# A change to a kernel

A Trainium2 kernel in raw Bass. Each change is traced through the code before it is run; then its result is given, and at the end why.

## The inputs

From the reference program:

~~~python
kernel_name = 'mk_conv_preact_d2_conv_nhwc64_r2_232b6f'
~~~

The reference program's inputs, by name, type and shape:

~~~text
x: float32 [8, 128, 128, 32]
L0_conv_w15: float32 [5, 5, 96, 32]
L0_conv_b15: float32 [32]
L0_conv_w25: float32 [5, 5, 32, 32]
L0_conv_b25: float32 [32]
L0_conv_w13: float32 [3, 3, 96, 32]
L0_conv_b13: float32 [32]
L0_conv_w23: float32 [3, 3, 32, 32]
L0_conv_b23: float32 [32]
L0_conv_w12: float32 [2, 2, 96, 32]
L0_conv_b12: float32 [32]
L0_conv_w22: float32 [2, 2, 32, 32]
L0_conv_b22: float32 [32]
L0_conv_wd1: float32 [3, 3, 32, 32]
L0_conv_bd1: float32 [32]
L0_conv_wd2: float32 [3, 3, 32, 32]
L0_conv_bd2: float32 [32]
L0_conv_wd3: float32 [3, 3, 32, 32]
L0_conv_bd3: float32 [32]
L0_conv_wca: float32 [1, 1, 32, 96]
L0_conv_bca: float32 [96]
L0_conv_wcb: float32 [3, 3, 128, 32]
L0_conv_bcb: float32 [32]
L0_conv_bn_gamma: float32 [32]
L0_conv_bn_beta: float32 [32]
L0_conv_bn_mean: float32 [32]
L0_conv_bn_var: float32 [32]
L0_conv_whf: float32 [1, 1, 96, 32]
L0_conv_bhf: float32 [32]
L1_conv_codebook: float32 [512, 32]
~~~

## The kernel

This version passes the check below. Parts that the changes do not touch are left out, as marked.

~~~python
import numpy as np
import concourse.bass as bass
from concourse import mybir
from concourse.alu_op_type import AluOpType as ALU
from contextlib import ExitStack
ACT = mybir.ActivationFunctionType
F32 = mybir.dt.float32
BF16 = mybir.dt.bfloat16
U32 = mybir.dt.uint32
P = 128
IMAGES, HEIGHT, WIDTH, CH = 8, 128, 128, 32
CODES = 512
ROWS = HEIGHT // 2
COLS = WIDTH // 2
BLK = 4
JN = COLS // BLK
PAD = 2
RP = ROWS + 2 * PAD
HALF = JN // 2
MAP = JN * ROWS
XCHUNKS = 8
CW = WIDTH // XCHUNKS * CH
QUADS = 2 * JN
LEAK = 0.3
PRIMED = 1
GN_EPS, BN_EPS = 1e-5, 1e-3
LL, HL, LH, HH = range(4)
BANDS = (LH, HL, HH)
CONVS = {
# ... lines 30 to 42 left out
ONE_BY_ONE = ("wca", "whf")
# ... lines 44 to 53 left out
SLOTS, FIRST = weight_slots()
NW = FIRST["end"]
ORDER = ["w15", "w13", "w25", "w12", "w23", "w22", "wd1", "wd2", "wd3"]
GROUP = {}
# ... lines 58 to 66 left out
NG = len(GROUP)
RING = 4
assert NG % RING == 0
COL = {n: i for i, n in enumerate(["b15", "b13", "b12", "b25", "b23", "b22", "bd1", "bd2", "bd3", "bca0", "bca1",
                                   "bca2", "bcb", "bn_gamma", "bn_beta", "bn_mean", "bn_var", "bhf"])}
def make_plan():
    plan = []
# ... lines 74 to 81 left out
        for half in range(2):
            plan.append(("mm", "wca", half, m, 0, 0))
    lead = 34
    steps = [("mean2",), ("var2",), ("bias2",)]
    steps += [x for q in range(QUADS) for x in ([("ychunk", q // 4)] if q % 4 == 0 else []) + [("quad", q)]]
    at = {}
    gap = (len(plan) - 12 - lead - 10) / QUADS
    at[lead] = steps[0:1]
    at[lead + 4] = steps[1:2]
    at[lead + 8] = steps[2:3]
    rest = steps[3:]
    for q in range(QUADS):
        k = 2 if q % 4 == 0 else 1
        at.setdefault(int(lead + 12 + gap * q), []).extend(rest[:k])
        rest = rest[k:]
    out = []
    for i, x in enumerate(plan):
        out += at.get(i, [])
# ... lines 100 to 120 left out
PLAN = make_plan()
MAKER = {"w25": "w15", "w23": "w13", "w22": "w12", "wd2": "wd1", "wd3": "wd2", "wca": "wd3"}
LEAKY = ORDER
HAS_EDGE = ["w15", "w13", "w12", "wd1", "wd2"]
def last_products():
    seen = {}
    for i, x in enumerate(PLAN):
        if x[0] == "mm":
            key = ("wca", x[3], x[2]) if x[1] == "wca" else (x[1], x[2])
            seen.setdefault(key, []).append(i)
    return {k: (v[0], v[-1]) for k, v in seen.items()}
SPAN = last_products()
MAP_DONE = [max(j for j in range(i) if PLAN[j][0] == "mm") for i, x in enumerate(PLAN) if x[0] == "cbmap"][:3]
EDGES = ((slice(0, P // 2), slice(1, JN), slice(0, JN - 1)),
         (slice(P // 2, P), slice(0, JN - 1), slice(1, JN)))
def wait(eng, sem, value):
    if not isinstance(value, int) or value > 0:
        eng.wait_ge(sem, value)
def wait_apart(eng, sem, value, passed):
    wait(eng, sem, value)
    eng.sem_inc(passed, 1)
def conv_vq_kernel(nc, x, weights, params, codes4, codebook, ident, group_mean, part_mask, out):
    ctx = ExitStack()
    with ctx:
        def sb(name, shape, dt=F32):
            return ctx.enter_context(nc.sbuf_tensor(name, shape, dt))
        def sem(name):
            return ctx.enter_context(nc.semaphore(name))
        w_sb = sb("w_sb", [P, NW, P])
        prm = sb("prm", [P, len(COL)])
        idn = sb("idn", [P, P])
        gmean = sb("gmean", [P, P])
        pmask = sb("pmask", [P, 4])
        cb4 = sb("cb4", [P, CODES])
        cbsq = sb("cbsq", [CH, CODES])
        cbs = sb("cbs", [P, CODES])
        negones = sb("negones", [CH, P])
        negmean = sb("negmean", [CH, P])
        ones3 = sb("ones3", [P, P], BF16)
        bparts = sb("bparts", [P, CODES], BF16)
        btmp = sb("btmp", [P, CODES], BF16)
        brest = sb("brest", [P, CODES])
        xnat = sb("xnat", [P, 2, CW])
        xord = sb("xord", [P, 2, CW])
        xt = sb("xt", [P, 2, 2, 2, 2, ROWS])
        sd = sb("sd", [P, 2, 2, 2, ROWS])
        bands = [sb(f"bands{i}", [P, 2, JN, 2, ROWS]) for i in range(2)]
        hf = [[sb(f"hf{m}{k}", [P, JN, RP]) for k in range(2)] for m in range(3)]
        lln = [sb(f"lln{k}", [P, JN, RP]) for k in range(2)]
        ha = [sb(f"ha{k}", [P, JN, RP]) for k in range(2)]
        hb = [sb(f"hb{k}", [P, JN, RP]) for k in range(2)]
        br = [sb(f"br{m}", [P, JN, ROWS]) for m in range(3)]
        wtmp = sb("wtmp", [P, 2, JN // 4, 2, ROWS])
        z = sb("z", [P, 2, HALF, ROWS])
        ync = sb("ync", [P, 2, CW])
        vqc = sb("vqc", [P, 2, CW])
        idx = sb("idx", [P, 2, 16, 8], U32)
        top8 = sb("top8", [P, 4, 8])
# ... lines 179 to 181 left out
        mall = [sb(f"mall{i}", [P, 1]) for i in range(2)]
# ... lines 183 to 189 left out
        scale2 = sb("scale2", [P, 1])
# ... lines 191 to 199 left out
        ring = [ctx.enter_context(nc.psum_tensor(f"ring{i}", [P, HALF, ROWS], F32)) for i in range(RING)]
        score = [ctx.enter_context(nc.psum_tensor(f"score{i}", [P, CODES], F32)) for i in range(4)]
# ... lines 202 to 204 left out
        s_init = sem("s_init")
# ... lines 206 to 210 left out
        s_agg = [sem(f"s_agg{i}") for i in range(2)]
# ... lines 212 to 228 left out
        s_neg = sem("s_neg")
        s_cbs = sem("s_cbs")
        s_bias = sem("s_bias")
        s_parts = sem("s_parts")
        s_quad = sem("s_quad")
        s_idx = sem("s_idx")
        s_yT = sem("s_yT")
        s_yev = sem("s_yev")
        s_gather = [sem(f"s_gather{i}") for i in range(2)]
# ... lines 238 to 240 left out
        s_bnv = sem("s_bnv")
        s_bnr = sem("s_bnr")
        s_bn = sem("s_bn")
        s_passed = [sem(f"s_passed{i}") for i in range(2)]
        s_top = sem("s_top")
        s_d0, s_dn, s_dc, s_dq = (sem(n) for n in ("s_d0", "s_dn", "s_dc", "s_dq"))
        LEAKY_TILE = {"w15": ha, "w13": hb, "w12": ha, "wd1": ha, "wd2": hb, "wd3": ha}
# ... lines 248 to 250 left out
        def rounds(eng, body):
            body(0, 0, True, False, True)
            with eng.Fori(0, (IMAGES - 2) // 2) as i:
                body(2 * i + 1, 1, True, True, True)
                body(2 * i + 2, 0, True, True, True)
            body(IMAGES - 1, 1, True, True, False)
            body(IMAGES, 0, False, True, False)
        def own(tile, half, rows=slice(PAD, PAD + ROWS)):
            return tile[:, half * HALF:(half + 1) * HALF, rows]
        def raw(par, slot):
            return bands[par][:, slot // 2, :, slot % 2, :]
        @block.sync
        def _(sp):
            def load(b, k):
                wait(sp, s_xord, XCHUNKS * b + k - 1)
                for e in range(2):
                    sp.dma_start(xnat[e * ROWS:(e + 1) * ROWS, k % 2, :],
                                 xv[b, e, :, k * CW:(k + 1) * CW] if isinstance(b, int) else
                                 xv[bass.ds(b, 1), e, :, k * CW:(k + 1) * CW].rearrange("b i n -> (b i) n")
                                 ).then_inc(s_x[k % 2], 16)
            def store(v, c):
                sp.wait_ge(s_add, PRIMED + XCHUNKS * v + c + 1)
                for e in range(2):
                    sp.dma_start(ov[v, e, :, c * CW:(c + 1) * CW] if isinstance(v, int) else
                                 ov[bass.ds(v, 1), e, :, c * CW:(c + 1) * CW].rearrange("b i n -> (b i) n"),
                                 vqc[e * ROWS:(e + 1) * ROWS, c % 2, :]).then_inc(s_store[c % 2], 16)
            for dst, src in ((idn, ident), (gmean, group_mean), (prm, params), (cb4, codes4), (pmask, part_mask)):
                sp.dma_start(dst[:, :], src[:, :]).then_inc(s_const, 16)
            for k in range(XCHUNKS):
                load(0, k)
            def body(b, par, conv, quant, nxt):
                if nxt:
                    for k in range(2):
                        load(b + 1, k)
                if quant:
                    for c in range(XCHUNKS - 1):
                        store(b - 1, c)
                if nxt:
                    for k in range(2, XCHUNKS):
                        load(b + 1, k)
                if quant:
                    store(b - 1, XCHUNKS - 1)
            rounds(sp, body)
            for i in range(2):
                sp.wait_ge(s_store[i], PRIMED + 32 * (XCHUNKS // 2) * IMAGES)
        @block.tensor
        def _(pe):
            def transpose4(dst, src, last):
                for n in range(4):
                    t = nc.tensor.transpose(dst[:, n * P:(n + 1) * P], src(n), idn[:, :])
                t.then_inc(last, 1)
            def xchunk(b, k):
                pe.wait_ge(s_xord, XCHUNKS * b + k + 1)
                if k == 0:
                    wait(pe, s_veps[0], b)
                if k >= 4:
                    pe.wait_ge(s_xev, XCHUNKS * b + k - 3)
                else:
                    wait(pe, s_idx, 4 * QUADS * (b - 1))
                transpose4(score[k % 4], lambda n: xord[:, k % 2, n * P:(n + 1) * P], s_xT)
            def combine(which, src, col, ready, n, done):
                pe.wait_ge(ready, n + 1)
                nc.tensor.matmul(score[col][:, 0:1], gmean[:, :], src, start=True, stop=True).then_inc(done, 1)
            def mean(which, n):
                if which == 0:
                    pe.wait_ge(s_xev, XCHUNKS * (n + 1))
                combine(which, mv[which][:, 0:1], 0, s_agg[which], n, s_mean[which])
            def var(which, n):
                combine(which, vsum[which][:, :], 1, s_dev[which], n, s_var[which])
            def bias2(v):
                pe.wait_ge(s_neg, v + 1)
                pe.wait_ge(s_cbs, v + 1)
                nc.tensor.matmul(score[2][:, :], negmean[:, :], cbs[0:CH, :], start=True, stop=False)
                nc.tensor.matmul(score[2][:, :], negones[:, :], cbsq[:, :], start=False, stop=True)\
                    .then_inc(s_bias, 1)
            def yview(par, wp, j):
                return bands[par][:, wp, j].rearrange("p e i -> p (e i)")
            def ychunk(v, par, c):
                if c:
                    pe.wait_ge(s_idx, 4 * QUADS * v + 16 * c - 3)
                else:
                    pe.wait_ge(s_parts, v + 1)
                transpose4(score[0], lambda n: yview(par, n % 2, 2 * c + n // 2), s_yT)
            def quad(v, par, q):
                if q:
                    pe.wait_ge(s_idx, 4 * QUADS * v + 4 * q)
                if q % 4 == 0:
                    pe.wait_ge(s_yev, XCHUNKS * v + q // 4 + 1)
                j, wp = q // 2, q % 2
                for g in range(4):
                    lo = 32 * g
                    nc.tensor.matmul(score[g][:, :], ones3[lo:lo + 3, :], bparts[lo:lo + 3, :],
                                     start=True, stop=False)
                for g in range(4):
                    lo = 32 * g
                    t = nc.tensor.matmul(score[g][:, :], yview(par, wp, j)[lo:lo + 32, :],
                                         cbs[lo:lo + 32, :], start=False, stop=True)
                t.then_inc(s_quad, 1)
            def sources(n, m):
                if n in ("w15", "w13", "w12"):
                    return hf[m]
                if n == "wcb":
                    return lln if m == 0 else hf[m - 1]
                if n == "whf":
                    return hf[m]
                return {"w25": ha, "w23": hb, "w22": ha, "wd1": hb, "wd2": ha, "wd3": hb, "wca": ha}[n]
            def inputs_ready(b, n, half, m, kind, new):
                if n == "w15" and half == 0:
                    pe.wait_ge(s_hfw, 6 * b + (m + 1 if kind == 0 else m + 4))
                elif n in MAKER and m == 0:
                    if kind == 0:
                        pe.wait_ge(s_leaky, len(LEAKY) * 2 * b + GROUP[MAKER[n], half] + 1)
                    elif half == 0:
                        pe.wait_ge(s_edge, len(HAS_EDGE) * b + HAS_EDGE.index(MAKER[n]) + 1)
# ... lines 365 to 399 left out
            def body(b, par, conv, quant, nxt):
                seen, v = set(), b - 1
                for i, step in enumerate(PLAN):
                    what = step[0]
                    if what == "mm" and conv:
                        product(i, b, *step[1:], seen)
                    elif quant and what == "mean2":
                        mean(1, v)
                    elif quant and what == "var2":
                        var(1, v)
                    elif quant and what == "bias2":
                        bias2(v)
                    elif quant and what == "ychunk":
                        ychunk(v, 1 - par, step[1])
                    elif quant and what == "quad":
                        quad(v, 1 - par, step[1])
                    elif nxt and what == "xchunk":
                        xchunk(b + 1, step[1])
                    elif nxt and what == "mean1":
                        mean(0, b + 1)
                    elif nxt and what == "var1":
                        var(0, b + 1)
            pe.wait_ge(s_const, 16 * 5)
            pe.wait_ge(s_init, 1)
            for k in range(XCHUNKS):
                xchunk(0, k)
            mean(0, 0)
            var(0, 0)
            rounds(pe, body)
        @block.scalar
        def _(act):
            for n in CONVS:
                hi = min([f for f in FIRST.values() if f > FIRST[n]])
                act.dma_start(w_sb[:, FIRST[n]:hi, :], weights[:, FIRST[n]:hi, :]).then_inc(s_w[n], 16)
            def col(name):
                return prm[:, COL[name]:COL[name] + 1]
            def edge_copy(tiles):
                for p, src, dst in EDGES:
                    t = nc.scalar.copy(tiles[1][p, dst, PAD:PAD + ROWS], tiles[0][p, src, PAD:PAD + ROWS])
                return t
            def evacuate(b, key):
# ... lines 441 to 454 left out
                elif n == "wca":
# ... lines 456 to 459 left out
                    if m == 2 and half == 1:
                        for k in range(3):
                            act.wait_ge(s_phf, 6 * b + 2 * k + 2)
                            edge_copy(hf[k]).then_inc(s_pedge, 1)
                elif n == "whf":
# ... lines 465 to 470 left out
                    t = nc.scalar.activation(br[1][:, half * HALF:(half + 1) * HALF, :], bank[:, :, :],
                                             ACT.Sigmoid, bias=bnb[:, :], scale=bns[:, :])
                    t.then_inc(s_free, 1)
            def xorder(b, k):
                act.wait_ge(s_x[k % 2], 32 * ((XCHUNKS // 2) * b + k // 2 + 1))
                wait(act, s_xT, XCHUNKS * b + k - 1)
                src = xnat[:, k % 2, :].rearrange("p (j g w c) -> p w j g c", g=4, w=2, c=CH)
                dst = xord[:, k % 2, :].rearrange("p (w j g c) -> p w j g c", w=2, g=4, c=CH)
                for w in range(2):
                    t = nc.scalar.copy(dst[:, w], src[:, w])
                t.then_inc(s_xord, 1)
            def xcopy(b, k):
                if k + 2 < XCHUNKS:
                    xorder(b, k + 2)
                act.wait_ge(s_xT, XCHUNKS * b + k + 1)
                wait(act, s_dwt, XCHUNKS * b + k - 1)
                nc.scalar.copy(xt[:, k % 2].rearrange("p w j e i -> p (w j e i)"), score[k % 4][:, :])\
                    .then_inc(s_xev, 1)
            def ycopy(v, c):
                act.wait_ge(s_yT, XCHUNKS * v + c + 1)
                act.wait_ge(s_add, PRIMED + XCHUNKS * v + max(c - 1, 0))
                dst = ync[:, c % 2, :].rearrange("p (j g w c) -> p j w g c", g=4, w=2, c=CH)
                src = score[0][:, :].rearrange("p (j w g c) -> p j w g c", g=4, w=2, c=CH)
                for j in range(2):
                    t = nc.scalar.copy(dst[:, j], src[:, j])
                t.then_inc(s_yev, 1)
            def normal_ll(n, par):
                act.wait_ge(s_norm, n + 1)
                wait(act, s_cbmap, 3 * (n - 1) + 1)
                src = raw(par, LL)
                nc.scalar.activation(lln[0][:, :, PAD:PAD + ROWS], src, ACT.Identity, bias=shift1[:, :],
# ... lines 502 to 506 left out
            def normal_own(n, par, m):
                if m < 2:
                    wait(act, s_cbmap, 3 * (n - 1) + m + 2)
                else:
                    wait(act, s_grp, NG * n)
                nc.scalar.activation(hf[m][0][:, :, PAD:PAD + ROWS], raw(par, BANDS[m]), ACT.Identity,
                                     bias=0.0, scale=scale1[:, :]).then_inc(s_hfw, 1)
            def normal_edge(n, par, m):
                for p, s, d in EDGES:
                    t = nc.scalar.activation(hf[m][1][p, d, PAD:PAD + ROWS], raw(par, BANDS[m])[p, s],
                                             ACT.Identity, bias=0.0, scale=scale1[p, :])
                t.then_inc(s_hfw, 1)
            def body(b, par, conv, quant, nxt):
                v = b - 1
                for i, step in enumerate(PLAN):
                    what = step[0]
                    if nxt and i == 0:
                        for k in range(2):
                            xorder(b + 1, k)
                    if quant and what == "ychunk":
                        ycopy(v, step[1])
                    elif nxt and what == "xchunk":
                        xcopy(b + 1, step[1])
                    elif nxt and what == "cbmap" and step[1] == 2:
                        normal_ll(b + 1, 1 - par)
                        normal_own(b + 1, 1 - par, 0)
                        normal_own(b + 1, 1 - par, 1)
                    elif conv and what == "mm":
                        for key, (_, last) in SPAN.items():
                            if last == i:
                                evacuate(b, key)
                if nxt:
                    normal_own(b + 1, 1 - par, 2)
                    for m in range(3):
                        normal_edge(b + 1, 1 - par, m)
# ... lines 542 to 554 left out
        def _(dve):
            def after(ins, sem, value):
                ins.then_inc(sem, 1)
                dve.wait_ge(sem, value)
# ... lines 559 to 566 left out
            def variance(which, n):
                dve.wait_ge(s_var[which], n + 1)
                nc.vector.tensor_scalar_add(veps[which][:, :], score[1][:, 0:1], GN_EPS).then_inc(s_veps[which], 1)
                dve.wait_ge(s_rstd[which], n + 1)
            NSTEP = 2 * XCHUNKS + 4
            def xchunk(n, par, k):
                base = NSTEP * n + 2 * k
                dve.wait_ge(s_xev, XCHUNKS * n + k + 1)
                slot = xt[:, k % 2]
                nc.vector.bn_stats(st1[:, k, :], slot.rearrange("p w j e i -> p (w j e i)"))
                wait(dve, s_dwt, XCHUNKS * n + k)
                nc.vector.tensor_tensor(sd[:, 0], slot[:, 0], slot[:, 1], ALU.add).then_inc(s_dn, 1)
                nc.vector.tensor_tensor(sd[:, 1], slot[:, 1], slot[:, 0], ALU.subtract).then_inc(s_dn, 1)
                dve.wait_ge(s_dn, base + 2)
                js = slice(2 * k, 2 * k + 2)
                pair = sd[:, :].rearrange("p s j e i -> p e j s i")
                nc.vector.tensor_tensor(bands[par][:, 0, js], pair[:, 0], pair[:, 1], ALU.add)
                nc.vector.tensor_tensor(bands[par][:, 1, js], pair[:, 1], pair[:, 0], ALU.subtract)\
                    .then_inc(s_dwt, 1)
            def aggregate1(n):
                wait_apart(dve, s_dwt, XCHUNKS * (n + 1), s_passed[0])
                nc.vector.bn_aggr(mv[0][:, :], st1[:, :, :]).then_inc(s_agg[0], 1)
            def mean1(n):
                statistics(0, n, s_dn, NSTEP * n + 2 * XCHUNKS)
            def var1(n, par):
                variance(0, n)
                wait(dve, s_hfw, 6 * n)
                nc.vector.tensor_scalar_mul(scale1[:, :], rstd[0][:, :], 0.5).then_inc(s_dn, 1)
                nc.vector.tensor_scalar(resid[par][:, :], rstd[0][:, :], 0.25, 0.25, ALU.mult, ALU.add)\
                    .then_inc(s_dn, 1)
                dve.wait_ge(s_dn, NSTEP * (n + 1))
                nc.vector.tensor_scalar(shift1[:, :], mall[0][:, :], rstd[0][:, :], -2.0, ALU.mult, ALU.mult)\
                    .then_inc(s_norm, 1)
            def leaky(b, n, half):
                g = GROUP[n, half]
                js = slice(half * HALF, (half + 1) * HALF)
                dst = own(LEAKY_TILE[n][0], half) if n in LEAKY_TILE else br[("w25", "w23", "w22").index(n)][:, js, :]
                dve.wait_ge(s_free, NG * b + g + 1)
                nc.vector.scalar_tensor_tensor(out=dst, in0=z[:, g % 2], scalar=LEAK, in1=z[:, g % 2],
                                               op0=ALU.mult, op1=ALU.max).then_inc(s_leaky, 1)
            def branch_sum(b, half):
                js = slice(half * HALF, (half + 1) * HALF)
                dve.wait_ge(s_leaky, len(LEAKY) * 2 * b + GROUP["w22", half] + 1)
                after(nc.vector.tensor_tensor(br[0][:, js, :], br[0][:, js, :], br[1][:, js, :], ALU.add),
                      s_dc, 2 * b + half + 1)
                nc.vector.tensor_tensor(own(hb[0], half), br[0][:, js, :], br[2][:, js, :], ALU.add)\
                    .then_inc(s_sum, 1)
            QSTEP = 1 + 3 + 4 * 4 + 1 + 2 + 4
            def finish(v, par):
                bn = bands[par]
                part = wtmp[:, :].rearrange("p e j s i -> p s j e i")
                base = QSTEP * v
                dve.wait_ge(s_free, NG * (v + 1))
                after(nc.vector.tensor_tensor(br[0][:, :, :], br[0][:, :, :], br[1][:, :, :], ALU.mult),
                      s_dq, base + 1)
                dve.wait_ge(s_hfw, 6 * v + 6)
                nc.vector.scalar_tensor_tensor(out=raw(par, LL), in0=raw(par, LL), scalar=0.25, in1=br[0][:, :, :],
                                               op0=ALU.mult, op1=ALU.add).then_inc(s_dq, 1)
                nc.vector.tensor_scalar(bn[:, :, :, 1], bn[:, :, :, 1], resid[par][:, :], None, ALU.mult)\
                    .then_inc(s_dq, 1)
                nc.vector.scalar_tensor_tensor(out=raw(par, LH), in0=raw(par, LH), scalar=0.25, in1=br[2][:, :, :],
                                               op0=ALU.mult, op1=ALU.add).then_inc(s_band, 1)
                dve.wait_ge(s_dq, base + 3)
                dve.wait_ge(s_band, v + 1)
                for r in range(4):
                    js = slice(r * JN // 4, (r + 1) * JN // 4)
                    at = base + 4 + 4 * r
                    nc.vector.tensor_tensor(wtmp[:, 0], bn[:, 0, js], bn[:, 1, js], ALU.subtract)\
                        .then_inc(s_dq, 1)
                    nc.vector.tensor_tensor(wtmp[:, 1], bn[:, 0, js], bn[:, 1, js], ALU.add)\
                        .then_inc(s_dq, 1)
                    dve.wait_ge(s_dq, at + 1)
                    nc.vector.tensor_tensor(bn[:, 0, js], part[:, 0], part[:, 1], ALU.subtract)\
                        .then_inc(s_dq, 1)
                    nc.vector.tensor_tensor(bn[:, 1, js], part[:, 0], part[:, 1], ALU.add)\
                        .then_inc(s_dq, 1)
                    dve.wait_ge(s_dq, at + 3)
                flat = bn[:, :].rearrange("p w j e i -> p (w j e i)")
                for k in range(8):
                    t = nc.vector.bn_stats(st2[:, k, :], flat[:, k * 512:(k + 1) * 512])
                t.then_inc(s_dq, 1)
                wait_apart(dve, s_dq, base + 20, s_passed[0])
                nc.vector.bn_aggr(mv[1][:, :], st2[:, :, :]).then_inc(s_agg[1], 1)
            def var2(v):
                variance(1, v)
                base = QSTEP * v + 22
                after(nc.vector.tensor_scalar_mul(scale2[:, :], rstd[1][:, :], 2.0), s_dq, base + 1)
                nc.vector.tensor_scalar(negmean[:, :], negones[:, :], mall[1][0:CH, :], None, ALU.mult)\
                    .then_inc(s_neg, 1)
                nc.vector.tensor_scalar(cbs[:, :], cb4[:, :], scale2[:, :], None, ALU.mult).then_inc(s_cbs, 1)
            def bias2(v):
                base = QSTEP * v + 23
                dve.wait_ge(s_bias, v + 1)
                after(nc.vector.tensor_copy(btmp[:, :], score[2][:, :]), s_dq, base + 1)
                after(nc.vector.scalar_tensor_tensor(out=brest[:, :], in0=btmp[:, :], scalar=pmask[:, 0:1],
                                                     in1=score[2][:, :], op0=ALU.mult, op1=ALU.add), s_dq, base + 2)
                after(nc.vector.tensor_copy(btmp[:, :], brest[:, :]), s_dq, base + 3)
                after(nc.vector.scalar_tensor_tensor(out=brest[:, :], in0=btmp[:, :], scalar=pmask[:, 1:2],
                                                     in1=brest[:, :], op0=ALU.mult, op1=ALU.add), s_dq, base + 4)
                nc.vector.tensor_copy(bparts[:, :], brest[:, :]).then_inc(s_parts, 1)
            def quad(v, q):
                c = q // 4
                if q % 4 == 0:
                    dve.wait_ge(s_add, PRIMED + XCHUNKS * v + max(c - 1, 0))
                wait_apart(dve, s_quad, QUADS * v + q + 1, s_passed[0])
                for g in range(4):
                    t = nc.vector.max(top8[:, g, :], score[g][:, :])
                t.then_inc(s_top, 1)
                wait_apart(dve, s_top, QUADS * v + q + 1, s_passed[0])
                for g in range(4):
                    nc.vector.max_index(idx[:, c % 2, 4 * (q % 4) + g, :], top8[:, g, :], score[g][:, :])\
                        .then_inc(s_idx, 1)
            def body(b, par, conv, quant, nxt):
                v = b - 1
                if quant:
                    finish(v, 1 - par)
                for i, step in enumerate(PLAN):
                    what = step[0]
                    if quant and what == "mean2":
                        statistics(1, v, s_dq, QSTEP * v + 20)
                    elif quant and what == "var2":
                        var2(v)
                    elif quant and what == "bias2":
                        bias2(v)
                    elif quant and what == "quad":
                        quad(v, step[1])
                    elif nxt and what == "xchunk":
                        xchunk(b + 1, 1 - par, step[1])
                        if step[1] == XCHUNKS - 1:
                            aggregate1(b + 1)
                    elif nxt and what == "mean1":
                        mean1(b + 1)
                    elif nxt and what == "var1":
                        var1(b + 1, 1 - par)
                    elif conv and what == "mm":
                        n, half = step[1], step[2]
                        if n in LEAKY and SPAN[n, half][1] == i:
                            leaky(b, n, half)
                            if n == "w22":
                                branch_sum(b, half)
            nc.vector.memset(negones[:, :], -1.0)
            nc.vector.memset(ones3[:, :], 1.0).then_inc(s_init, 1)
            dve.wait_ge(s_const, 16 * 5)
            after(nc.vector.tensor_tensor(cbsq[:, :], cb4[0:CH, :], cb4[0:CH, :], ALU.mult), s_d0, 1)
            def col(name):
                return prm[:, COL[name]:COL[name] + 1]
            nc.vector.tensor_scalar_add(bnv[:, :], col("bn_var"), BN_EPS).then_inc(s_bnv, 1)
            dve.wait_ge(s_bnr, 1)
            after(nc.vector.tensor_tensor(bns[:, :], bnr[:, :], col("bn_gamma"), ALU.mult), s_d0, 2)
            after(nc.vector.tensor_tensor(bnt[:, :], col("bcb"), col("bn_mean"), ALU.subtract), s_d0, 3)
# ... lines 717 to 728 left out
        def _(pool):
            def rsqrt(dst, src, done):
                nc.gpsimd.tensor_tensor(dst[:, :], src[:, :], power[:, :], ALU.pow).then_inc(done, 1)
            def norm(which, n):
                pool.wait_ge(s_veps[which], n + 1)
                rsqrt(rstd[which], veps[which], s_rstd[which])
            def gathers(v, q):
                c = q // 4
                if q % 4 == 0:
                    pool.wait_ge(s_store[c % 2], PRIMED + 32 * ((XCHUNKS // 2) * v + c // 2))
                for g in range(4):
                    wait_apart(pool, s_idx, 4 * (QUADS * v + q) + g + 1, s_passed[1])
                    w = 8 * (q % 4 // 2) + 2 * g + q % 2
                    nc.gpsimd.indirect_dma_start(
                        vqc[:, c % 2, w * CH:(w + 1) * CH], None, codebook[:, :],
                        bass.IndirectOffsetOnAxis(idx[:, c % 2, 4 * (q % 4) + g, 0:1], 0))\
                        .then_inc(s_gather[c % 2], 16)
            def add(v, c):
                pool.wait_ge(s_yev, XCHUNKS * v + c + 1)
                pool.wait_ge(s_gather[c % 2], 256 * ((XCHUNKS // 2) * v + c // 2 + 1))
                nc.gpsimd.tensor_tensor(vqc[:, c % 2, :], vqc[:, c % 2, :], ync[:, c % 2, :], ALU.add)\
                    .then_inc(s_add, 1)
            def attend(b, m):
                for half in range(2):
                    js = slice(half * HALF, (half + 1) * HALF)
                    pool.wait_ge(s_free, NG * b + GROUP["wca", m, half] + 1)
                    nc.gpsimd.tensor_tensor(own(hf[m][0], half), own(hf[m][0], half), br[m][:, js, :], ALU.mult)\
                        .then_inc(s_phf, 1)
            def body(b, par, conv, quant, nxt):
                v = b - 1
                for i, step in enumerate(PLAN):
                    what = step[0]
                    if quant and what == "var2":
                        norm(1, v)
                    elif quant and what == "quad":
                        gathers(v, step[1])
                        if step[1] % 4 == 1 and step[1] > 4:
                            add(v, step[1] // 4 - 1)
                    elif nxt and what == "var1":
                        norm(0, b + 1)
                    elif conv and what == "mm":
                        for m in range(3):
                            if SPAN["wca", m, 1][1] == i:
                                attend(b, m)
                        if quant and SPAN["wca", 2, 1][1] == i:
                            add(v, XCHUNKS - 1)
                if quant and not conv:
                    add(v, XCHUNKS - 1)
            for counter in (s_add, *s_store):
                pool.sem_inc(counter, PRIMED)
            nc.gpsimd.memset(power[:, :], -0.5)
            tiles = [t for pair in (*hf, lln, ha, hb) for t in pair]
            for t in tiles:
                last = nc.gpsimd.memset(t[:, :, :], 0.0)
            last.then_inc(s_zero, 1)
            pool.wait_ge(s_zero, 1)
            pool.wait_ge(s_bnv, 1)
            rsqrt(bnr, bnv, s_bnr)
            norm(0, 0)
# ... lines 788 to 806 left out
def kernel(**inputs):
# ... lines 808 to 814 left out
    params = np.stack([np.tile(a[n], BLK) for n in COL], axis=1)
    code = a["L1_conv_codebook"]
    f32 = np.float32
    part = np.arange(P) % 32
    arrays = {
# ... lines 820 to 822 left out
        "codes4": np.ascontiguousarray(np.tile(code.T, (BLK, 1))),
        "codebook": code,
        "ident": np.eye(P, dtype=f32),
        "group_mean": np.tile(np.eye(CH, dtype=f32), (BLK, BLK)) / f32(BLK),
# ... lines 827 to 829 left out
    args = [nc.dram_tensor(f"in_{n}", arrays[n].shape, F32, kind="ExternalInput").ap() for n in names]
    out = nc.dram_tensor("out", (IMAGES, HEIGHT, WIDTH, CH), F32, kind="ExternalOutput").ap()
# ... lines 832 to 835 left out
~~~

## The check

Each version is built for the chip and then run in the instruction-level simulator with its race detector on. The run must end, and the outputs must be finite and agree with the reference within bounds. A version can fail by a data race, a semaphore race, a deadlock, NaN or inf, wrong values, a read of memory that it has not written, or a refusal by the build. The simulator fills memory that was never written with NaN and refuses most reads of bytes that still belong to an earlier tile. The race detector takes semaphore waits and drains, with what follows from them, as order. Queue order serves between TensorE's matmuls and transposes, except in the row-tile case below; on another engine it does not order a compute instruction's write after an earlier compute instruction's read, whatever the distance. It also counts as data races, when nothing orders them, two engines on one PSUM bank and 32-partition quadrant, reads included; two matmuls from different row tiles of one tiling mode into one bank and quadrant; and two Pool instructions in which different Q7 cores both read or both write the same 16 partitions, the cores being counted from each operand's start partition. A wait on an engine's compute instruction covers its earlier compute instructions. Most reads of SBUF or PSUM bytes last written under another tensor's name are refused, padding included.

## Change 1, to the kernel above

~~~diff
--- before.py
+++ after.py
@@ -5,7 +5,7 @@
 from contextlib import ExitStack
 ACT = mybir.ActivationFunctionType
 F32 = mybir.dt.float32
-BF16 = mybir.dt.bfloat16
+F32R = mybir.dt.float32r
 U32 = mybir.dt.uint32
 P = 128
 IMAGES, HEIGHT, WIDTH, CH = 8, 128, 128, 32
@@ -20,7 +20,13 @@
 MAP = JN * ROWS
 XCHUNKS = 8
 CW = WIDTH // XCHUNKS * CH
-QUADS = 2 * JN
+TILES = WIDTH
+JTILES = TILES // JN
+CTILES = TILES // XCHUNKS
+BANKS = 4
+PARTS = 3
+STACKED = 16 * PARTS * BLK
+KST = PARTS * CH + 2
 LEAK = 0.3
 PRIMED = 1
 GN_EPS, BN_EPS = 1e-5, 1e-3
@@ -82,18 +88,13 @@
         for half in range(2):
             plan.append(("mm", "wca", half, m, 0, 0))
     lead = 34
-    steps = [("mean2",), ("var2",), ("bias2",)]
-    steps += [x for q in range(QUADS) for x in ([("ychunk", q // 4)] if q % 4 == 0 else []) + [("quad", q)]]
-    at = {}
-    gap = (len(plan) - 12 - lead - 10) / QUADS
-    at[lead] = steps[0:1]
-    at[lead + 4] = steps[1:2]
-    at[lead + 8] = steps[2:3]
-    rest = steps[3:]
-    for q in range(QUADS):
-        k = 2 if q % 4 == 0 else 1
-        at.setdefault(int(lead + 12 + gap * q), []).extend(rest[:k])
-        rest = rest[k:]
+    at = {lead: [("mean2",)], lead + 4: [("var2",)], lead + 8: [("bias2",)]}
+    steps = [x for c in range(XCHUNKS)
+             for x in [("ychunk", c)] + [("tile", t) for t in range(c * CTILES, (c + 1) * CTILES)]]
+    places = [i for i in range(lead + 12, len(plan) - 6)
+              if not (plan[i][1] in ("w22", "wd1", "wd2", "wd3") and plan[i][4] == 1)]
+    for k, x in enumerate(steps):
+        at.setdefault(places[k * len(places) // len(steps)], []).append(x)
     out = []
     for i, x in enumerate(plan):
         out += at.get(i, [])
@@ -139,6 +140,8 @@
 def wait_apart(eng, sem, value, passed):
     wait(eng, sem, value)
     eng.sem_inc(passed, 1)
+def unit(c, t=None):
+    return (CTILES + 1) * c + (0 if t is None else 1 + t)
 def conv_vq_kernel(nc, x, weights, params, codes4, codebook, ident, group_mean, part_mask, out):
     ctx = ExitStack()
     with ctx:
@@ -152,26 +155,26 @@
         gmean = sb("gmean", [P, P])
         pmask = sb("pmask", [P, 4])
         cb4 = sb("cb4", [P, CODES])
-        cbsq = sb("cbsq", [CH, CODES])
         cbs = sb("cbs", [P, CODES])
-        negones = sb("negones", [CH, P])
-        negmean = sb("negmean", [CH, P])
-        ones3 = sb("ones3", [P, P], BF16)
-        bparts = sb("bparts", [P, CODES], BF16)
-        btmp = sb("btmp", [P, CODES], BF16)
-        brest = sb("brest", [P, CODES])
+        factors = sb("factors", [P, P])
+        cst = sb("cst", [P, CODES], F32R)
+        yh = sb("yh", [P, 2, 2, P], F32R)
+        yl = sb("yl", [P, 2, 2, P], F32R)
+        yst = sb("yst", [P, 2, BLK, 2, P], F32R)
         xnat = sb("xnat", [P, 2, CW])
         xord = sb("xord", [P, 2, CW])
         xt = sb("xt", [P, 2, 2, 2, 2, ROWS])
         sd = sb("sd", [P, 2, 2, 2, ROWS])
+        chigh = xt[:, 0].rearrange("p w j e i -> p (w j e i)").bitcast(F32R)
+        brest = sd[:, :].rearrange("p s j e i -> p (s j e i)")
         bands = [sb(f"bands{i}", [P, 2, JN, 2, ROWS]) for i in range(2)]
         hf = [[sb(f"hf{m}{k}", [P, JN, RP]) for k in range(2)] for m in range(3)]
         lln = [sb(f"lln{k}", [P, JN, RP]) for k in range(2)]
         ha = [sb(f"ha{k}", [P, JN, RP]) for k in range(2)]
         hb = [sb(f"hb{k}", [P, JN, RP]) for k in range(2)]
         br = [sb(f"br{m}", [P, JN, ROWS]) for m in range(3)]
-        wtmp = sb("wtmp", [P, 2, JN // 4, 2, ROWS])
         z = sb("z", [P, 2, HALF, ROWS])
+        wtmp = z[:, :].rearrange("p e (j s) i -> p e j s i", s=2)
         ync = sb("ync", [P, 2, CW])
         vqc = sb("vqc", [P, 2, CW])
         idx = sb("idx", [P, 2, 16, 8], U32)
@@ -230,7 +233,11 @@
         s_cbs = sem("s_cbs")
         s_bias = sem("s_bias")
         s_parts = sem("s_parts")
-        s_quad = sem("s_quad")
+        s_yh = sem("s_yh")
+        s_yl = sem("s_yl")
+        s_yst = [sem(f"s_yst{i}") for i in range(2)]
+        s_ones = sem("s_ones")
+        s_tile = sem("s_tile")
         s_idx = sem("s_idx")
         s_yT = sem("s_yT")
         s_yev = sem("s_yev")
@@ -278,13 +285,24 @@
                 sp.dma_start(dst[:, :], src[:, :]).then_inc(s_const, 16)
             for k in range(XCHUNKS):
                 load(0, k)
+            def stack(v, j):
+                sp.wait_ge(s_yl, JN * v + j + 1)
+                if j >= 2:
+                    sp.wait_ge(s_tile, TILES * v + JTILES * (j - 1))
+                for k, part in enumerate((yh, yl, yh)):
+                    for g in range(BLK):
+                        sp.dma_start(yst[k * CH:(k + 1) * CH, j % 2, g].bitcast(F32),
+                                     part[g * CH:(g + 1) * CH, j % 2].bitcast(F32)).then_inc(s_yst[j % 2], 16)
             def body(b, par, conv, quant, nxt):
                 if nxt:
                     for k in range(2):
                         load(b + 1, k)
                 if quant:
-                    for c in range(XCHUNKS - 1):
-                        store(b - 1, c)
+                    for j in range(JN):
+                        stack(b - 1, j)
+                        if j >= 4 and j % 2 == 0:
+                            store(b - 1, j // 2 - 2)
+                    store(b - 1, XCHUNKS - 2)
                 if nxt:
                     for k in range(2, XCHUNKS):
                         load(b + 1, k)
@@ -306,7 +324,7 @@
                 if k >= 4:
                     pe.wait_ge(s_xev, XCHUNKS * b + k - 3)
                 else:
-                    wait(pe, s_idx, 4 * QUADS * (b - 1))
+                    wait(pe, s_idx, TILES * (b - 1))
                 transpose4(score[k % 4], lambda n: xord[:, k % 2, n * P:(n + 1) * P], s_xT)
             def combine(which, src, col, ready, n, done):
                 pe.wait_ge(ready, n + 1)
@@ -320,32 +338,31 @@
             def bias2(v):
                 pe.wait_ge(s_neg, v + 1)
                 pe.wait_ge(s_cbs, v + 1)
-                nc.tensor.matmul(score[2][:, :], negmean[:, :], cbs[0:CH, :], start=True, stop=False)
-                nc.tensor.matmul(score[2][:, :], negones[:, :], cbsq[:, :], start=False, stop=True)\
+                nc.tensor.matmul(score[2][:, :], factors[:, :], cbs[:, :], start=True, stop=True)\
                     .then_inc(s_bias, 1)
             def yview(par, wp, j):
                 return bands[par][:, wp, j].rearrange("p e i -> p (e i)")
+            def bank_free(v, u):
+                if u < BANKS:
+                    pe.wait_ge(s_parts, v + 1)
+                    return
+                c, t = divmod(u - BANKS, CTILES + 1)
+                if t == 0:
+                    pe.wait_ge(s_yev, XCHUNKS * v + c + 1)
+                else:
+                    pe.wait_ge(s_idx, TILES * v + CTILES * c + t)
             def ychunk(v, par, c):
-                if c:
-                    pe.wait_ge(s_idx, 4 * QUADS * v + 16 * c - 3)
-                else:
-                    pe.wait_ge(s_parts, v + 1)
-                transpose4(score[0], lambda n: yview(par, n % 2, 2 * c + n // 2), s_yT)
-            def quad(v, par, q):
-                if q:
-                    pe.wait_ge(s_idx, 4 * QUADS * v + 4 * q)
-                if q % 4 == 0:
-                    pe.wait_ge(s_yev, XCHUNKS * v + q // 4 + 1)
-                j, wp = q // 2, q % 2
-                for g in range(4):
-                    lo = 32 * g
-                    nc.tensor.matmul(score[g][:, :], ones3[lo:lo + 3, :], bparts[lo:lo + 3, :],
-                                     start=True, stop=False)
-                for g in range(4):
-                    lo = 32 * g
-                    t = nc.tensor.matmul(score[g][:, :], yview(par, wp, j)[lo:lo + 32, :],
-                                         cbs[lo:lo + 32, :], start=False, stop=True)
-                t.then_inc(s_quad, 1)
+                bank_free(v, unit(c))
+                transpose4(score[unit(c) % BANKS], lambda n: yview(par, n % 2, 2 * c + n // 2), s_yT)
+            def tile(v, t):
+                c, j = t // CTILES, t // JTILES
+                u = unit(c, t % CTILES)
+                bank_free(v, u)
+                if t % JTILES == 0:
+                    pe.wait_ge(s_yst[j % 2], STACKED * ((JN // 2) * v + j // 2 + 1))
+                wp, g = t % JTILES // BLK, t % BLK
+                nc.tensor.matmul(score[u % BANKS][:, :], yst[0:KST, j % 2, g, wp], cst[0:KST, :],
+                                 start=True, stop=True).then_inc(s_tile, 1)
             def sources(n, m):
                 if n in ("w15", "w13", "w12"):
                     return hf[m]
@@ -411,8 +428,8 @@
                         bias2(v)
                     elif quant and what == "ychunk":
                         ychunk(v, 1 - par, step[1])
-                    elif quant and what == "quad":
-                        quad(v, 1 - par, step[1])
+                    elif quant and what == "tile":
+                        tile(v, step[1])
                     elif nxt and what == "xchunk":
                         xchunk(b + 1, step[1])
                     elif nxt and what == "mean1":
@@ -421,6 +438,7 @@
                         var(0, b + 1)
             pe.wait_ge(s_const, 16 * 5)
             pe.wait_ge(s_init, 1)
+            pe.wait_ge(s_ones, 1)
             for k in range(XCHUNKS):
                 xchunk(0, k)
             mean(0, 0)
@@ -471,6 +489,12 @@
                     t = nc.scalar.activation(br[1][:, half * HALF:(half + 1) * HALF, :], bank[:, :, :],
                                              ACT.Sigmoid, bias=bnb[:, :], scale=bns[:, :])
                     t.then_inc(s_free, 1)
+            def high(v, par, j):
+                act.wait_ge(s_agg[1], v + 1)
+                if j >= 2:
+                    act.wait_ge(s_yst[j % 2], STACKED * ((JN // 2) * v + j // 2))
+                nc.scalar.copy(yh[:, j % 2], bands[par][:, :, j].rearrange("p w e i -> p w (e i)"))\
+                    .then_inc(s_yh, 1)
             def xorder(b, k):
                 act.wait_ge(s_x[k % 2], 32 * ((XCHUNKS // 2) * b + k // 2 + 1))
                 wait(act, s_xT, XCHUNKS * b + k - 1)
@@ -490,7 +514,7 @@
                 act.wait_ge(s_yT, XCHUNKS * v + c + 1)
                 act.wait_ge(s_add, PRIMED + XCHUNKS * v + max(c - 1, 0))
                 dst = ync[:, c % 2, :].rearrange("p (j g w c) -> p j w g c", g=4, w=2, c=CH)
-                src = score[0][:, :].rearrange("p (j w g c) -> p j w g c", g=4, w=2, c=CH)
+                src = score[unit(c) % BANKS][:, :].rearrange("p (j w g c) -> p j w g c", g=4, w=2, c=CH)
                 for j in range(2):
                     t = nc.scalar.copy(dst[:, j], src[:, j])
                 t.then_inc(s_yev, 1)
@@ -523,7 +547,13 @@
                     if nxt and i == 0:
                         for k in range(2):
                             xorder(b + 1, k)
-                    if quant and what == "ychunk":
+                    if quant and what == "mean2":
+                        for j in range(2):
+                            high(v, 1 - par, j)
+                    elif quant and what == "tile":
+                        if step[1] % JTILES == JTILES // 2 and step[1] // JTILES + 2 < JN:
+                            high(v, 1 - par, step[1] // JTILES + 2)
+                    elif quant and what == "ychunk":
                         ycopy(v, step[1])
                     elif nxt and what == "xchunk":
                         xcopy(b + 1, step[1])
@@ -611,7 +641,7 @@
                       s_dc, 2 * b + half + 1)
                 nc.vector.tensor_tensor(own(hb[0], half), br[0][:, js, :], br[2][:, js, :], ALU.add)\
                     .then_inc(s_sum, 1)
-            QSTEP = 1 + 3 + 4 * 4 + 1 + 2 + 4
+            QSTEP = 1 + 2 + 4 * 4 + 1 + 2 + 1 + 3
             def finish(v, par):
                 bn = bands[par]
                 part = wtmp[:, :].rearrange("p e j s i -> p s j e i")
@@ -651,31 +681,34 @@
                 variance(1, v)
                 base = QSTEP * v + 22
                 after(nc.vector.tensor_scalar_mul(scale2[:, :], rstd[1][:, :], 2.0), s_dq, base + 1)
-                nc.vector.tensor_scalar(negmean[:, :], negones[:, :], mall[1][0:CH, :], None, ALU.mult)\
-                    .then_inc(s_neg, 1)
-                nc.vector.tensor_scalar(cbs[:, :], cb4[:, :], scale2[:, :], None, ALU.mult).then_inc(s_cbs, 1)
+                nc.vector.tensor_scalar(factors[0:CH, :], idn[0:CH, :], 0.0, mall[1][0:CH, :],
+                                        ALU.mult, ALU.subtract).then_inc(s_neg, 1)
+                nc.vector.tensor_scalar(cbs[0:3 * CH, :], cb4[0:3 * CH, :], scale2[0:3 * CH, :], None, ALU.mult)\
+                    .then_inc(s_cbs, 1)
             def bias2(v):
                 base = QSTEP * v + 23
+                hh, lo, bb = slice(0, 2 * CH), slice(2 * CH, 3 * CH), slice(3 * CH, KST)
+                nc.vector.tensor_copy(cst[hh, :], cbs[hh, :])
+                after(nc.vector.tensor_copy(chigh[lo, :], cbs[lo, :]), s_dq, base + 1)
+                nc.vector.tensor_tensor(cst[lo, :], cbs[lo, :], chigh[lo, :], ALU.subtract)
                 dve.wait_ge(s_bias, v + 1)
-                after(nc.vector.tensor_copy(btmp[:, :], score[2][:, :]), s_dq, base + 1)
-                after(nc.vector.scalar_tensor_tensor(out=brest[:, :], in0=btmp[:, :], scalar=pmask[:, 0:1],
-                                                     in1=score[2][:, :], op0=ALU.mult, op1=ALU.add), s_dq, base + 2)
-                after(nc.vector.tensor_copy(btmp[:, :], brest[:, :]), s_dq, base + 3)
-                after(nc.vector.scalar_tensor_tensor(out=brest[:, :], in0=btmp[:, :], scalar=pmask[:, 1:2],
-                                                     in1=brest[:, :], op0=ALU.mult, op1=ALU.add), s_dq, base + 4)
-                nc.vector.tensor_copy(bparts[:, :], brest[:, :]).then_inc(s_parts, 1)
-            def quad(v, q):
-                c = q // 4
-                if q % 4 == 0:
+                after(nc.vector.tensor_copy(chigh[bb, :], score[2][bb, :]), s_dq, base + 2)
+                after(nc.vector.scalar_tensor_tensor(out=brest[bb, :], in0=chigh[bb, :], scalar=pmask[bb, 0:1],
+                                                     in1=score[2][bb, :], op0=ALU.mult, op1=ALU.add),
+                      s_dq, base + 3)
+                nc.vector.tensor_copy(cst[bb, :], brest[bb, :]).then_inc(s_parts, 1)
+            def maximum(v, t):
+                u = unit(t // CTILES, t % CTILES)
+                if t % CTILES == 0:
+                    c = t // CTILES
                     dve.wait_ge(s_add, PRIMED + XCHUNKS * v + max(c - 1, 0))
-                wait_apart(dve, s_quad, QUADS * v + q + 1, s_passed[0])
-                for g in range(4):
-                    t = nc.vector.max(top8[:, g, :], score[g][:, :])
-                t.then_inc(s_top, 1)
-                wait_apart(dve, s_top, QUADS * v + q + 1, s_passed[0])
-                for g in range(4):
-                    nc.vector.max_index(idx[:, c % 2, 4 * (q % 4) + g, :], top8[:, g, :], score[g][:, :])\
-                        .then_inc(s_idx, 1)
+                wait_apart(dve, s_tile, TILES * v + t + 1, s_passed[0])
+                nc.vector.max(top8[:, t % 4, :], score[u % BANKS][:, :]).then_inc(s_top, 1)
+            def index(v, t):
+                u = unit(t // CTILES, t % CTILES)
+                wait_apart(dve, s_top, TILES * v + t + 1, s_passed[0])
+                nc.vector.max_index(idx[:, t // CTILES % 2, t % CTILES, :], top8[:, t % 4, :],
+                                    score[u % BANKS][:, :]).then_inc(s_idx, 1)
             def body(b, par, conv, quant, nxt):
                 v = b - 1
                 if quant:
@@ -688,8 +721,13 @@
                         var2(v)
                     elif quant and what == "bias2":
                         bias2(v)
-                    elif quant and what == "quad":
-                        quad(v, step[1])
+                    elif quant and what == "tile":
+                        t = step[1]
+                        maximum(v, t)
+                        if t:
+                            index(v, t - 1)
+                        if t == TILES - 1:
+                            index(v, t)
                     elif nxt and what == "xchunk":
                         xchunk(b + 1, 1 - par, step[1])
                         if step[1] == XCHUNKS - 1:
@@ -704,10 +742,11 @@
                             leaky(b, n, half)
                             if n == "w22":
                                 branch_sum(b, half)
-            nc.vector.memset(negones[:, :], -1.0)
-            nc.vector.memset(ones3[:, :], 1.0).then_inc(s_init, 1)
+            squares = slice(3 * CH, P)
+            nc.vector.memset(factors[0:3 * CH, :], 0.0)
+            nc.vector.memset(factors[squares, :], -1.0).then_inc(s_init, 1)
             dve.wait_ge(s_const, 16 * 5)
-            after(nc.vector.tensor_tensor(cbsq[:, :], cb4[0:CH, :], cb4[0:CH, :], ALU.mult), s_d0, 1)
+            after(nc.vector.tensor_tensor(cbs[squares, :], cb4[squares, :], cb4[squares, :], ALU.mult), s_d0, 1)
             def col(name):
                 return prm[:, COL[name]:COL[name] + 1]
             nc.vector.tensor_scalar_add(bnv[:, :], col("bn_var"), BN_EPS).then_inc(s_bnv, 1)
@@ -732,17 +771,19 @@
             def norm(which, n):
                 pool.wait_ge(s_veps[which], n + 1)
                 rsqrt(rstd[which], veps[which], s_rstd[which])
-            def gathers(v, q):
-                c = q // 4
-                if q % 4 == 0:
+            def gather(v, t):
+                c, k = t // CTILES, t % CTILES
+                if k == 0:
                     pool.wait_ge(s_store[c % 2], PRIMED + 32 * ((XCHUNKS // 2) * v + c // 2))
-                for g in range(4):
-                    wait_apart(pool, s_idx, 4 * (QUADS * v + q) + g + 1, s_passed[1])
-                    w = 8 * (q % 4 // 2) + 2 * g + q % 2
-                    nc.gpsimd.indirect_dma_start(
-                        vqc[:, c % 2, w * CH:(w + 1) * CH], None, codebook[:, :],
-                        bass.IndirectOffsetOnAxis(idx[:, c % 2, 4 * (q % 4) + g, 0:1], 0))\
-                        .then_inc(s_gather[c % 2], 16)
+                wait_apart(pool, s_idx, TILES * v + t + 1, s_passed[1])
+                w = 8 * (k // JTILES) + 2 * (k % BLK) + k % JTILES // BLK
+                nc.gpsimd.indirect_dma_start(
+                    vqc[:, c % 2, w * CH:(w + 1) * CH], None, codebook[:, :],
+                    bass.IndirectOffsetOnAxis(idx[:, c % 2, k, 0:1], 0)).then_inc(s_gather[c % 2], 16)
+            def low(v, par, j):
+                pool.wait_ge(s_yh, JN * v + j + 1)
+                nc.gpsimd.tensor_tensor(yl[:, j % 2], bands[par][:, :, j].rearrange("p w e i -> p w (e i)"),
+                                        yh[:, j % 2], ALU.subtract).then_inc(s_yl, 1)
             def add(v, c):
                 pool.wait_ge(s_yev, XCHUNKS * v + c + 1)
                 pool.wait_ge(s_gather[c % 2], 256 * ((XCHUNKS // 2) * v + c // 2 + 1))
@@ -758,12 +799,18 @@
                 v = b - 1
                 for i, step in enumerate(PLAN):
                     what = step[0]
-                    if quant and what == "var2":
+                    if quant and what == "mean2":
+                        for j in range(2):
+                            low(v, 1 - par, j)
+                    elif quant and what == "var2":
                         norm(1, v)
-                    elif quant and what == "quad":
-                        gathers(v, step[1])
-                        if step[1] % 4 == 1 and step[1] > 4:
-                            add(v, step[1] // 4 - 1)
+                    elif quant and what == "tile":
+                        t = step[1]
+                        if t % JTILES == JTILES // 2 and t // JTILES + 2 < JN:
+                            low(v, 1 - par, t // JTILES + 2)
+                        gather(v, t)
+                        if t % CTILES == 5 and t > CTILES:
+                            add(v, t // CTILES - 1)
                     elif nxt and what == "var1":
                         norm(0, b + 1)
                     elif conv and what == "mm":
@@ -777,6 +824,8 @@
             for counter in (s_add, *s_store):
                 pool.sem_inc(counter, PRIMED)
             nc.gpsimd.memset(power[:, :], -0.5)
+            nc.gpsimd.memset(yst[3 * CH:KST].rearrange("p s g w n -> p (s g w n)"), 1.0).then_inc(s_ones, 1)
+            pool.wait_ge(s_ones, 1)
             tiles = [t for pair in (*hf, lln, ha, hb) for t in pair]
             for t in tiles:
                 last = nc.gpsimd.memset(t[:, :, :], 0.0)
~~~

### Trace

1. Hunks, in order:
 - Types: `BF16` gives way to `F32R`.
 - Constants: `TILES`=128, `JTILES`=8, `CTILES`=16, `BANKS`=4, `STACKED`=192, `KST`=98 replace `QUADS`.
 - `make_plan`: "quad" steps become 128 "tile" steps plus 8 "ychunk".
 - `unit` numbers the users of the four score banks.
 - Buffers: `cbsq`, `negones`, `negmean`, `ones3`, `bparts`, `btmp` go; `factors`, `cst`, `yh`, `yl`, `yst` come. `chigh` becomes a view of `xt[:, 0]`, `brest` of `sd`, `wtmp` of `z`.
 - Semaphores `s_yh`, `s_yl`, `s_yst[2]`, `s_ones`, `s_tile` replace `s_quad`.
 - SP gains `stack`.
 - PE gets a one-matmul `bias2`, plus `bank_free` and `tile`.
 - ACT gains `high`, and `ycopy` reads a rotating bank.
 - DVE: `QSTEP`, `var2`, `bias2`, `maximum`/`index` and the initial memsets change.
 - Pool: `gather` per tile, `low`, the `yst` ones.

2. Counts of `s_dq`. `QSTEP` = 1+2+16+1+2+1+3 = 26. `finish` gives 1+2+16+1 = 20, `statistics` (left out) must give 2 because `var2` starts at 22, `var2` gives 1, and `bias2` waits at base+1..+3 with base 23, ending at 26. The old value was 27, with four waits in `bias2`. The numbers agree.

3. `stack` counts. Three parts times four groups is 12 DMAs of 16, which is 192 = `STACKED`. For v=0: j=0 takes `s_yst[0]` to 192, j=2 to 384, j=14 to 1536. Tile 0 waits for 192*(0+0+1)=192; tile 64 (j=8) waits for 192*5=960; tile 120 (j=15) waits for 192*8 on `s_yst[1]`. Can two stacks of one parity be in flight together? Stack j=2 waits `s_tile` >= 8, and tile 0 has waited for the full 192. Closed.

4. Does the pipeline stall? Stack 2c must precede tile 16c. Its `low` stands at tile 16c-12. `store(c-2)` follows stack 2c and needs `add(c-2)`, which stands at tile 16(c-1)+5 = 16c-11. Stack 2c itself waits for `s_tile` >= 16c-8. `gather` of chunk c at tile 16c waits for `store(c-2)`, which is already reachable. Final stores: `store(6)` needs `add(6)` at tile 117, and stack 15 has waited only for tile 112. No cycle appears.

5. Score banks. Tile t=0 of chunk 0 is unit 1, bank 1, and waits for `s_parts`. Tile 3 is unit 4: `divmod(0,17)` gives (0,0), so it waits for `s_yev` >= 1, the reader of bank 0. Tile 4 is unit 5: (0,1), `s_idx` >= 1, the reader of bank 1. Chunk 1's transposes are unit 17: 13 = (0,13), `s_idx` >= 13, which is tile 12, unit 13, bank 1, the same bank. Last tile: unit 135, 131 = 7*17+12, `s_idx` >= 124, tile 123. Right.

6. `top8[t % 4]` reused by `max`: is the earlier `max_index` ordered? `maximum(4)` waits for tile 4, whose matmul waited for `s_idx` >= 1. At a chunk border, tile 16c+2 has u-4 = 17c-1, so t=16 and the wait is 16c; this covers every earlier index. Closed.

7. `yh` and `yl` reuse. `high(j)` waits for `s_yst` of stack j-2, so the DMAs have read both; `low(j)` follows through `s_yh`. Across images, `high(v,0)` waits for `s_agg[1]` >= v+1, after DVE has consumed all earlier `s_tile`. Closed.

8. `chigh` on `xt[:, 0]`. The next `xcopy(b+1, 0)` follows `s_xT`, whose transposes waited for `s_idx` >= 128b, itself behind `s_parts`. Earlier reads by `bn_stats` are covered by `aggregate1`'s wait for `s_dwt` 8(n+1). `brest` on `sd` goes the same way. These are views of one tensor name. Closed.

9. Operand legality. Partition starts are 0, 64 and 96 with 64, 32 and 2 rows; `factors[96:]` starts at 96 with 32. Matmul output is 512 fp32, one bank. Rows 96-97 of `yst` are written by Pool and `s_ones` is waited for by PE. `cbs` rows 96-127 hold squares, written once; `var2` writes only 0..95. How the builder treats `F32R` DVE, ACT and Pool outputs is not settled by the Trainium skill; the printed lines show each being written in that type by an instruction or bitcast on both DMA sides.

10. `var2` into `bias2` on DVE. The last instruction of `var2` is `tensor_scalar(cbs[0:3 * CH, :], ...).then_inc(s_cbs, 1)`. The first of `bias2` is `nc.vector.tensor_copy(cst[hh, :], cbs[hh, :])`, then `tensor_copy(chigh[lo, :], cbs[lo, :])`. Does DVE wait for `s_cbs` between? Only PE does. `dve.wait_ge(s_bias, v + 1)`, which would carry it back, stands after both copies and the subtract. Earlier the first act of `bias2` was exactly that wait, and `cbs` was read by PE alone. Plan positions lead+4 and lead+8 are four products apart; a `leaky` there would wait for `s_free`, which says nothing of `cbs`. The VectorE page of the Trainium skill states that the drain between two DVE instructions does not make a same-engine read after write safe without a semaphore. The read of `cbs` is unordered after its write on the printed lines, in the first quantised image.

11. `wtmp` on `z`. `finish(v)` runs at the start of DVE's body b=v+1 and writes and reads all of `z` for r=0..3. ACT fills `z[g % 2]` in `evacuate`, partly left out. Before `finish`: `s_free` >= NG*(v+1) puts all of image v's evacuations earlier, and through wca's products also the leaky reads. After it: group 0 of image b is ("w15", 0). Its products wait for `s_hfw` 6b+m+1, which ACT produces without needing `finish`. A slot wait on `s_leaky` for groups 0 and 1 could ask only for leaky steps of image b-1, all issued before `finish`. From group 2 on, leaky 0 of image b stands behind `finish`. `high`'s `s_agg[1]` wait is at mean2 (34 products in) and would cover only evacuations after it. Where the w15 spans end is left out. The diff adds no wait in `evacuate` or `finish`, while `wtmp` was private before. A second race if the first spans end before mean2, ACT write against DVE accesses.

12. Remaining: `factors[0:CH]` is rewritten after the previous bias matmul, which DVE saw through `s_bias`. `cst` is rewritten after all previous tiles were seen through `s_tile`. Both close.

13. Weighing. Counts, banks and the DMA ring hold. Two orderings are missing: `cbs` into `cst`/`chigh` on DVE, fully visible, and the `z` alias, dependent partly on unseen lines. Both are unordered accesses to SBUF. The `z` conflict would be met first, during `finish(0)`; the `cbs` one shortly after, in `bias2(0)`. The forecast is a data race, the remaining doubt being the builder's treatment of the new type.

Verdict before the run: it fails with a data race (chance of passing: 8 in 100).

### Result

The version was refused by the build.

~~~text
AssertionError: memset: ap has dtype dt.float32r, which MEMSET cannot write (the compiler back end fails NEFF generation with NCC_IXCG864, an ISA check); memset a float32 bitcast of the access pattern instead, ap.bitcast(dt.float32), which fills it with the constant's float32 bits (a float32r matmul truncates the low 12 mantissa bits of whatever the tile holds)
  line 881, in kernel: conv_vq_kernel(nc, *args, out)
  line 767, in conv_vq_kernel: @block.gpsimd
  line 827, in _: nc.gpsimd.memset(yst[3 * CH:KST].rearrange("p s g w n -> p (s g w n)"), 1.0).then_inc(s_ones, 1)
~~~

## Trying a fix

The message refuses the Pool memset at line 827: `yst` is allocated as `F32R`, so the slice `yst[3 * CH:KST]` is float32r, which MEMSET cannot write. Change 1 gave `yst` that type and added the line; no other printed memset targets `F32R`. A float32 bitcast of the same bytes, holding an exact 1.0, is needed. Three orderings would surface next. DVE's `bias2` reads `cbs` without a wait (step 10). ACT may fill `z` while `finish` uses it as `wtmp` (step 11; a guess, since `evacuate` is partly left out). The `yst` memset starts at partition 96, so Q7 core 0 writes partitions that another core writes in the unwaited `power` memset before it. Each gets a wait, or an order, at its reader or writer, keeping the shared buffers.

~~~diff
--- before.py
+++ after.py
@@ -548,4 +548,6 @@
                         for k in range(2):
                             xorder(b + 1, k)
+                    if quant and i == 0:
+                        act.wait_ge(s_agg[1], v + 1)
                     if quant and what == "mean2":
                         for j in range(2):
@@ -689,4 +691,5 @@
                 base = QSTEP * v + 23
                 hh, lo, bb = slice(0, 2 * CH), slice(2 * CH, 3 * CH), slice(3 * CH, KST)
+                dve.wait_ge(s_cbs, v + 1)
                 nc.vector.tensor_copy(cst[hh, :], cbs[hh, :])
                 after(nc.vector.tensor_copy(chigh[lo, :], cbs[lo, :]), s_dq, base + 1)
@@ -824,7 +827,8 @@
             for counter in (s_add, *s_store):
                 pool.sem_inc(counter, PRIMED)
+            nc.gpsimd.memset(yst[3 * CH:KST].rearrange("p s g w n -> p (s g w n)").bitcast(F32), 1.0)\
+                .then_inc(s_ones, 1)
+            pool.wait_ge(s_ones, 1)
             nc.gpsimd.memset(power[:, :], -0.5)
-            nc.gpsimd.memset(yst[3 * CH:KST].rearrange("p s g w n -> p (s g w n)"), 1.0).then_inc(s_ones, 1)
-            pool.wait_ge(s_ones, 1)
             tiles = [t for pair in (*hf, lln, ha, hb) for t in pair]
             for t in tiles:
~~~

The bitcast removes the refused type, and `s_ones` now stands between the partition-96 memset and every other Pool memset. `s_cbs` orders the codebook reads. ACT's wait for `s_agg[1]` puts each new fill of `z` after `finish(v)`, which needs only ACT work of earlier bodies, so no cycle is expected. The risks are Pool's mixed float32 and float32r subtract, which the build had not yet reached, a deadlock or race through left-out lines, and values from the split product. Chance of passing: 66 in 100.

The patched version passed the check.

The run confirms that the bitcast removes the refusal and that the four edits pass together; it was not run on a chip. The bitcast cures the fault. "Three orderings would surface next" is unproven, since no edit was tested alone. The `z` wait guesses at left-out lines, as does the `power` order, whose tile's shape is left out. ACT gives up any overlap of its evacuations with `finish`; the wait may exceed what is needed.

## Why change 1 failed

The rule comes from the message: a MEMSET may not write through a float32r access pattern, while a float32 bitcast of the same bytes is accepted. `rearrange` keeps the tile's type, so the view in the refused line was still float32r. The low 12 mantissa bits of 1.0 are zero, so the truncation in the matmul changes nothing. Before the change, the constant rows were `ones3`, declared `BF16` and filled by a DVE memset that the build accepted.

On a chip. The build refuses this version, so no program exists and nothing reaches a chip.

The trace in hindsight. Step 9 went wrong. It left open how the builder treats `F32R` outputs, then closed with "each being written in that type by an instruction or bitcast on both DMA sides". It lumped MEMSET in with copies and arithmetic, and checked only the partitions and the semaphore of the `yst` fill. The contrast was printed: `stack` bitcasts both sides to `F32`, while the memset of the same tile does not. That should have raised legality per instruction.

Step 10 names a real missing wait, and the patched version adds `dve.wait_ge(s_cbs, v + 1)` before the copies of `cbs`. Whether its absence alone fails the check was not run.

Step 11 rests partly on left-out lines. If the first spans end after "mean2", the `s_agg[1]` wait in `high` already protects `z`; the patched version adds an earlier wait without showing that it is needed. Step 13 was wrong to forecast a data race ahead of the refusal, and it counted the `z` ordering as missing while saying itself that this depends partly on unseen lines. No step set the `yst` memset, which starts at partition 96, against the `power` memset before it, with no wait between them. If `power` spans the partitions from 96 on, as its left-out declaration would settle, that is one more missing ordering than the two that step 13 counted.

To carry over. When a change gives a tile the type float32r, check every instruction that writes it, one opcode at a time, initial fills included. By this message a MEMSET needs a float32 bitcast of the access pattern.
